# A change to a kernel

A Trainium2 kernel in raw Bass. Each change is traced through the code before it is run; then its result is given, and at the end why.

## The inputs

The reference program's inputs, by name, type and shape:

~~~text
L0_attn_x: float32 [8, 1024, 256]
L0_attn_Wq: float32 [16, 256, 16]
L0_attn_Wk: float32 [16, 256, 16]
L0_attn_Wv: float32 [16, 256, 16]
L0_ffn_Wg: float32 [256, 1024]
L0_ffn_bg: float32 [1024]
L0_ffn_Wu: float32 [256, 1024]
L0_ffn_bu: float32 [1024]
L0_ffn_Wd: float32 [1024, 256]
L0_ffn_bd: float32 [256]
L0_ffn_Wq: float32 [256, 512]
L0_ffn_keys: float32 [4, 64, 2, 64]
L0_ffn_down_embed: float32 [1024, 256]
L0_ffn_up_embed: float32 [1024, 256]
L1_attn_wq: float32 [128, 256]
L1_attn_wk: float32 [128, 256]
L1_attn_wv: float32 [128, 256]
L1_attn_wo: float32 [256, 128]
L1_ffn_Wm: float32 [256, 256]
L1_ffn_bm: float32 [256]
L1_ffn_expert_emb: float32 [32, 16]
L1_ffn_W1: float32 [16, 32, 128]
L1_ffn_b1: float32 [16, 128]
L1_ffn_W2: float32 [16, 128, 32]
L1_ffn_b2: float32 [16, 32]
L1_ffn_Wo: float32 [256, 256]
L1_ffn_bo: float32 [256]
~~~

## The kernel

This version passes the check below. Parts that the changes do not touch are left out, as marked.

~~~python
from contextlib import ExitStack
import numpy as np
import concourse.bass as bass
from concourse import mybir
F32 = mybir.dt.float32
BF16 = mybir.dt.bfloat16
F32R = mybir.dt.float32r
ALU = mybir.AluOpType
ACT = mybir.ActivationFunctionType
AX = mybir.AxisListType
P = 128
D = 256
DC = D // P
T = 1024
KT = T // P
BANK = 512
EPS = 1e-5
FAR = -1e30
def wait(engine, sem, value):
    if not isinstance(value, int) or value > 0:
        engine.wait_ge(sem, value)
# ... lines 22 to 42 left out
def ln_scales(nc, STATS, MEAN, RS, tag, loads=None, consts=None):
    with ExitStack() as ctx:
        VE, DM, SD, R0, R1 = (STATS[:, :, i] for i in (0, 3, 1, 4, 2))
# ... lines 46 to 83 left out
def causal_attention(nc, x, X, STATS, MEAN, RS, B, Wq, Wk, Wv, ident, identb):
    H, HS = Wq.shape[0], Wq.shape[2]
# ... lines 86 to 118 left out
        at = 6
# ... lines 120 to 141 left out
        total, spent, at, done = sum(w for _, w in pieces), 0.0, 0, 0.0
# ... lines 143 to 155 left out
        n, (g, c, _) = i // NG, GROUPS[i % NG]
# ... lines 157 to 168 left out
    with ExitStack() as ctx:
        def sb(name, shape, dt=F32):
            return ctx.enter_context(nc.sbuf_tensor(name, shape, dt))
        def sem(name):
            return ctx.enter_context(nc.semaphore(name))
# ... lines 174 to 178 left out
        XT = sb("xnT", [P, DC, T])
# ... lines 180 to 184 left out
        XN = sb("xn", [P, 2, D])
        M2 = sb("maxima", [P, HH, 2 * KT])
        NM = sb("row_max", [P, 2, G * KT])
        MP = sb("max_parts", [G * KT, 2, P], F32R)
        OS = sb("outT", [P, 2, BANK])
        RZ = sb("recip_sum", [P, 4, G])
        WS = [PT[:, 0, i, :].rearrange("p (c f h d) -> p c f d h", c=DC, f=2, h=HH) for i in range(2)]
        ON = OS[:, :, 0:4 * G * HS].rearrange("p a (t j d) -> p a t j d", t=4, j=G)
        F = [ctx.enter_context(nc.psum_tensor(f"front{i}", [P, BANK], F32)) for i in range(3)]
# ... lines 194 to 203 left out
        xn_ready = sem("xn_ready")
        front_done = sem("front_done")
        freed = {False: sem("front_free"), True: sem("front_free_act")}
        rounded = sem("rounded")
        masked = sem("masked")
# ... lines 209 to 304 left out
        def _(pe):
# ... lines 306 to 336 left out
            def score_rows(k, n, g, pr, i, e):
# ... lines 338 to 344 left out
                for a, (qt, kc) in enumerate(MAXB[i]):
                    diag = kc == qt // 4
                    at = (a + 1) * w
# ... lines 348 to 366 left out
            front = {"x": turn_x, "w": values, "p": project, "m": score_rows, "t": turn_maxima, "o": turn_out}
            def scores(i, pr):
# ... lines 369 to 373 left out
                bank = ST[pr]
                at = first_query(c, kt)
# ... lines 376 to 381 left out
            def weigh(i):
                n, (g, c, kt) = i // NG, GROUPS[i % NG]
                if i in MASKED:
                    pe.wait_ge(masked, MASKED.index(i) + 1)
                else:
                    pe.wait_ge(probs_ready, 2 * i + 2)
                if kt == 0:
                    wait(pe, out_ready, phase(i))
                at = first_query(c, kt)
                for j in range(G):
                    mm = nc.tensor.matmul(PV[32 * j:32 * (j + 1), at:BANK], V[:, n % 2, kt, (G * g + j) * HV:(G * g + j) * HV + 32],
                                          PT[:, i % NPT, j, at:BANK], start=(kt == 0), stop=(kt == 4 * c + 3),
                                          tile_position=(0, 32 * j))
                mm.then_inc(pv_done, 1)
# ... lines 396 to 403 left out
        def _(act):
# ... lines 405 to 420 left out
            def project(k, n, u):
                at, uses = (4 * n + u) % 3, (4 * n + u) // 3
# ... lines 423 to 425 left out
            def exponential(i, pr):
                g, c, kt = GROUPS[i % NG]
                at = first_query(c, kt)
# ... lines 429 to 431 left out
                nc.scalar.activation(PT[:, i % NPT, 2 * pr:2 * pr + 2, at:BANK], ST[pr][:, :, at:BANK], ACT.Exp,
                                     scale=SCALE).then_inc(probs_ready, 1)
# ... lines 434 to 439 left out
            front = {"x": turn_x, "w": values, "p": project}
# ... lines 441 to 447 left out
        def _(dve):
            nc.vector.memset(M2[:, :, :], -3e38)
            dve.drain()
            def norm(b, t):
                at = KT * b + t
                nc.vector.tensor_scalar(XN[:, t % 2, :], X[:, at, :], MEAN[:, at:at + 1], RS[:, at:at + 1],
                                        ALU.subtract, ALU.mult).then_inc(xn_ready, 1)
# ... lines 455 to 461 left out
            def project(k, n, u):
                dve.wait_ge(rounded, SPLITS.index(("p", n, u)) + 1)
                at = (4 * n + u) % 3
                nc.vector.tensor_tensor(PC[:, at, 1, :], F[k % 3][:, :], PC[:, at, 0, :].bitcast(F32), ALU.subtract)\
                  .then_inc(freed[False], 1)
            def row_max(k, n, g, pr, i, e):
                h = G * g + 2 * pr + e
                w, parts = width(*MAXB[i][0]), len(MAXB[i])
                dve.wait_ge(front_done, k + 1)
                at = [2 * qt + kc for qt, kc in MAXB[i]]
# ... lines 472 to 479 left out
            def turn_maxima(k, n, g):
# ... lines 481 to 485 left out
                nc.vector.scalar_tensor_tensor(out=MP[:, 1, :], in0=turned, scalar=-1.0, in1=MP[:, 0, :].bitcast(F32),
                                               op0=ALU.mult, op1=ALU.subtract).then_inc(freed[False], 1)
                dve.drain()
                dve.sem_inc(maxp_ready, 1)
            def add_out(k, ph):
                n, g, c = ph // 4, ph // 2 % 2, ph % 2
                b, hf = divmod(n, 2)
                dve.wait_ge(front_done, k + 1)
                o = F[k % 3][:, :].rearrange("p (t j e) -> p t j e", t=4, j=G)
                nc.vector.reciprocal(RZ[:, :, :], o[:, :, :, HS])
                dve.drain()
                nc.vector.tensor_tensor(ON[:, ph % 2], o[:, :, :, 0:HS], RZ[:, :, :].unsqueeze(3).to_broadcast([P, 4, G, HS]),
                                        ALU.mult).then_inc(freed[False], 1)
                dve.drain()
                cols = slice((hf * HH + g * G) * HS, (hf * HH + (g + 1) * G) * HS)
                tiles = slice(KT * b + 4 * c, KT * b + 4 * c + 4)
                nc.vector.tensor_tensor(X[:, tiles, cols], X[:, tiles, cols],
                                        ON[:, ph % 2].rearrange("p t j d -> p t (j d)"), ALU.add).then_inc(outs_added, 1)
                if (hf, g) == (1, 1):
                    dve.drain()
                    for t in range(4):
                        tile_stats(nc, X, STATS, KT * b + 4 * c + t)
            front = {"x": turn_x, "p": project, "m": row_max, "t": turn_maxima, "o": add_out}
# ... lines 509 to 511 left out
def expert_weights(nc, WQ, KY, DN, loaded, MT, DT, WQT, KB, ident):
    NK, _, H, KD = KY.shape
    NB = DN.shape[1]
    with ExitStack() as ctx:
# ... lines 516 to 520 left out
        with nc.Block() as block:
            @block.tensor
            def _(pe):
                pe.wait_ge(loaded, 16 * (DC + 3))
                n = 0
                for s, r in PAIRS:
                    wait(pe, copied, n - 1)
# ... lines 528 to 532 left out
                for s, r in PAIRS:
                    wait(pe, copied, n - 1)
                    nc.tensor.transpose(PS[n % 2][:, 0:NK],
                                        KY[:, s, 2 * r:2 * (r + 1), :].rearrange("k h n -> k (h n)"),
                                        ident[0:NK, 0:NK]).then_inc(filled, 1)
                    n += 1
                for c in range(DC):
                    wait(pe, copied, n)
                    for i, (s, r) in enumerate(PAIRS):
# ... lines 542 to 545 left out
                for b in range(NB):
                    wait(pe, copied, n - 1)
                    for c in range(DC):
                        mm = nc.tensor.transpose(PS[n % 2][:, c * P:(c + 1) * P],
                                                 DN[:, b, c * P:(c + 1) * P], ident[:, :])
# ... lines 551 to 553 left out
            def _(dve):
                nc.vector.memset(KB[:, :, :, :], 0.0)
                dve.drain()
# ... lines 557 to 561 left out
                for s, r in PAIRS:
                    dve.wait_ge(filled, n + 1)
                    nc.vector.tensor_copy(KB[0:KD, s, r, 0:NK], PS[n % 2][0:KD, 0:NK])
                    nc.vector.tensor_copy(KB[KD:P, s, r, NK:P], PS[n % 2][KD:P, 0:NK]).then_inc(copied, 1)
                    n += 1
                for c in range(DC):
                    dve.wait_ge(filled, n + 1)
                    nc.vector.tensor_copy(MT[:, c, :], PS[n % 2][:, :]).then_inc(copied, 1)
                    n += 1
                for b in range(NB):
                    dve.wait_ge(filled, n + 1)
                    nc.vector.tensor_copy(DT[:, :, b * P:(b + 1) * P],
                                          PS[n % 2][:, 0:D].rearrange("p (c e) -> p c e", c=DC)).then_inc(copied, 1)
                    n += 1
def expert_ffn(nc, X, STATS, MEAN, RS, B, Wg, bg, Wu, bu, Wd, bd, Wq, keys, down, up, ident):
    H, NK, _, KD = keys.shape
    NE = down.shape[0]
    NB = NE // P
    NR = NE // NK
    FF = Wg.shape[1]
    FB = FF // P
    TT = 4
# ... lines 584 to 589 stand in the diff
        def sem(name):
            return ctx.enter_context(nc.semaphore(name))
        MT = sb("sim_weights", [P, DC, 2 * H * NK])
        DT = sb("downT", [P, DC, NE])
        UP = sb("up_sb", [P, NB, D])
        wg = sb("wg_sb", [P, DC, FF])
        wu = sb("wu_sb", [P, DC, FF])
        wd = sb("wd_sb", [P, FB, D])
# ... lines 598 to 620 stand in the diff
        KY = early[0:NK, sizes[1]:sizes[2]].rearrange("p (s h n) -> p s h n", s=2, h=H)
        DN = early[:, sizes[2]:sizes[3]].rearrange("p (b d) -> p b d", b=NB)
        WQT = early2[:, 0:H * D].rearrange("p (s r d) -> p s r d", s=2, r=H // 2)
        KB = early2[:, H * D:H * (D + P)].rearrange("p (s r k) -> p s r k", s=2, r=H // 2)
        prep_in = sem("prep_in")
        def loads(sp):
            for c in range(DC):
                sp.dma_start(WQ[:, c, :, :], Wq[c * P:(c + 1) * P, :].rearrange("p (s n) -> p s n", s=2))\
                  .then_inc(prep_in, 16)
            for s in range(2):
# ... lines 631 to 633 left out
                sp.dma_start(dst, src).then_inc(weights_in, 16)
        moves = [(UP[:, :, :], up.rearrange("(b p) d -> p b d", p=P)),
                 (wg[:, :, :], Wg.rearrange("(c p) f -> p c f", p=P)),
                 (wu[:, :, :], Wu.rearrange("(c p) f -> p c f", p=P)),
                 (wd[:, :, :], Wd.rearrange("(b p) d -> p b d", p=P)),
                 (bdr[:, :], bd.rearrange("(a d) -> a d", a=1).to_broadcast([P, D]))]
        for b in range(FB):
            moves.append((bgc[:, b:b + 1], bg[b * P:(b + 1) * P].rearrange("(p a) -> p a", a=1)))
            moves.append((buc[:, b:b + 1], bu[b * P:(b + 1) * P].rearrange("(p a) -> p a", a=1)))
        ALL_IN = 16 * len(moves)
# ... lines 644 to 653 stand in the diff
        front_free = sem("front0_free")
        dg_done = sem("dg_done")
# ... lines 656 to 936 stand in the diff
    cos, sin = np.cos(ang), np.sin(ang)
    return (np.concatenate([cos, cos]).astype(np.float32), np.concatenate([-sin, sin]).astype(np.float32))
def rotary_attention(nc, X, STATS, MEAN, RS, B, Wq, Wk, Wv, Wo, cos_d, sin_d, ident):
    HD = Wq.shape[0]
    SCALE = 1.0 / float(np.sqrt(HD))
    UNITS = [("x", t) for t in range(KT)] + [("v", 0), ("r", 0, 0, 0), ("v", 1)] + \
            [("r", side, q, swapped) for side in range(2) for q in range(2) for swapped in range(2)][1:]
    UPB = len(UNITS)
    UNITS_AT = [range(0, 4), range(4, 8), range(8, 9), range(9, 11), range(11, 13), range(13, 14),
                range(14, 16), range(16, 17), range(17, 18), range(0), range(0)]
    with ExitStack() as ctx:
        def sb(name, shape, dt=F32):
            return ctx.enter_context(nc.sbuf_tensor(name, shape, dt))
        def sem(name):
            return ctx.enter_context(nc.semaphore(name))
# ... lines 952 to 954 left out
        COS = sb("cos_sb", [HD, T])
        SIN = sb("sin_sb", [HD, T])
        XN = sb("xn1", [P, KT, D])
        XT = sb("xnT1", [P, DC, T])
        QR = sb("q_turned", [HD, 2, T])
        KR = sb("k_turned", [HD, 2, T])
        RC = sb("rot_cos_part", [HD, BANK])
        RSN = sb("rot_sin_part", [HD, BANK])
        V = sb("values1", [P, 2, KT, HD])
        PQ = sb("probs", [P, 2, T])
# ... lines 965 to 967 left out
        NB = sb("neg_max1", [P, 2])
        ZS = sb("row_sum", [P, 4])
        RZ = sb("recip_sum1", [P, 4])
        F = [ctx.enter_context(nc.psum_tensor(f"front1_{i}", [P, BANK], F32)) for i in range(2)]
        SC = ctx.enter_context(nc.psum_tensor("scores1", [P, T], F32))
        TP = ctx.enter_context(nc.psum_tensor("turned1", [P, KT, P], F32))
        OP = ctx.enter_context(nc.psum_tensor("pv1", [P, BANK], F32))
        YP = ctx.enter_context(nc.psum_tensor("proj1", [P, BANK], F32))
        weights_in = sem("weights1_in")
        front_done = sem("front1_done")
        front_free = sem("front1_free")
        xn_ready = sem("xn1_ready")
# ... lines 980 to 999 left out
        def _(pe):
            pe.sem_inc(turned_done, 2)
            pe.sem_inc(pv_done, 2)
            pe.sem_inc(out_done, 2)
            pe.wait_ge(weights_in, 16 * 6)
            for i in range(4):
                pe.wait_ge(front_free, i + 1)
                for c in range(DC):
                    mm = nc.tensor.transpose(F[i % 2][:, c * P:(c + 1) * P], RAW[:, i, c * P:(c + 1) * P], ident[:, :])
                mm.then_inc(front_done, 1)
            pe.wait_ge(front_free, 4 + 2)
            def fill(b, u):
                k = 4 + UPB * b + u
                kind = UNITS[u][0]
                bank = F[u % 2]
                if kind == "x":
                    pe.wait_ge(xn_ready, KT * b + UNITS[u][1] + 1)
                if u == KT:
                    pe.wait_ge(front_free, k + 2)
                pe.wait_ge(front_free, k + 1)
# ... lines 1020 to 1078 left out
        def _(act):
# ... lines 1080 to 1082 left out
            with act.Fori(0, B) as b:
                for t in range(KT + 1):
# ... lines 1085 to 1090 left out
                    if t < KT:
                        act.wait_ge(max_ready, n + 1)
                        act.wait_ge(turned_done, n + 1)
                        nc.scalar.activation(PQ[:, t % 2, :], SC[:, :], ACT.Exp, bias=NB[:, t % 2:t % 2 + 1],
                                             scale=SCALE, accum_out=ZS[:, t % 4:t % 4 + 1]).then_inc(exp_done, 1)
# ... lines 1096 to 1100 left out
        def _(dve):
# ... lines 1102 to 1117 left out
            def norm(b, t):
                nc.vector.tensor_scalar(XN[:, t, :], X[:, KT * b + t, :], MEAN[:, bass.ds(KT * b + t, 1)],
                                        RS[:, bass.ds(KT * b + t, 1)], ALU.subtract, ALU.mult).then_inc(xn_ready, 1)
            def empty(b, par, u):
                dve.wait_ge(front_done, 4 + UPB * b + u + 1)
                kind = UNITS[u][0]
                bank = F[u % 2]
# ... lines 1125 to 1132 left out
                else:
                    _, side, q, swapped = UNITS[u]
                    tok = slice(q * BANK, (q + 1) * BANK)
# ... lines 1136 to 1186 left out
def mixture_ffn(nc, X, STATS, MEAN, RS, B, Wm, bm, emb, W1, b1, W2, b2, Wo, bo, out, ident):
    HD, E = emb.shape
    I = W1.shape[2]
    G = P // HD
    HC = D // P
    H = G * HC
    TT = 4
    TM = TT * P
    NM = B * KT // TT
# ... lines 1196 to 1198 left out
    GE, GGROUPS = 4, 4
    NG = NU // GE
    with ExitStack() as ctx:
        def sb(name, shape, dt=F32):
            return ctx.enter_context(nc.sbuf_tensor(name, shape, dt))
        def sem(name):
            return ctx.enter_context(nc.semaphore(name))
# ... lines 1206 to 1214 left out
        XN = sb("xn2", [P, TT, D])
        XT = sb("xnT2", [P, DC, TM])
# ... lines 1217 to 1226 left out
        RZ = sb("gate_recip", [P, TT, H])
        GH = sb("gelu_out", [I, 4, 2, TM])
        GS = sb("gates_spread", [P, GGROUPS, GE, TM])
# ... lines 1230 to 1246 left out
        xn_ready = sem("xn2_ready")
# ... lines 1248 to 1374 left out
            def hidden(m, par, u, first):
                hc, e = divmod(u, E)
                for p in range(2):
                    k = 2 * u + p
                    if k >= HPB:
                        pe.wait_ge(gelu_done, NP * m + k - HPB + 1)
                    elif not first:
                        held = next(i for i in range(NP - 1, 0, -1) if i % HPB == k)
                        pe.wait_ge(gelu_done, NP * m - NP + held + 1)
                    for j in range(2):
                        mm = nc.tensor.matmul(HP[k % HPB][:, j, :], w1s[:, e, :], HS[:, par, G * hc + 2 * p + j, :],
                                              start=True, stop=True)
                    mm.then_inc(a_done, 1)
# ... lines 1388 to 1431 left out
            def sum_up(m, par):
                pool.wait_ge(xn_ready, TT * (m + 1))
                xs = X[:, TT * m:TT * (m + 1), :]
                nc.gpsimd.tensor_tensor(xs, xs, bor[:, :].unsqueeze(1).to_broadcast([P, TT, D]), ALU.add)\
                  .then_inc(biased, 1)
                for u in range(NU):
                    hc, e = divmod(u, E)
                    n = NU * m + u
                    pool.wait_ge(y_ready, n + 2)
                    pool.wait_ge(y_added, n + 1)
                    if e == 0:
                        pool.sem_inc(y_added, 1)
                    else:
                        nc.gpsimd.tensor_tensor(CM[:, par, hc, :], CM[:, par, hc, :], Y[:, u % 2, :], ALU.add)\
                          .then_inc(y_added, 1)
# ... lines 1447 to 1476 left out
            def norm(m, half, _):
                for t in range(2 * half, 2 * half + 2):
                    nc.vector.tensor_scalar(XN[:, t, :], X[:, TT * m + t, :], MEAN[:, TT * m + t:TT * m + t + 1],
                                            RS[:, TT * m + t:TT * m + t + 1], ALU.subtract, ALU.mult).then_inc(xn_ready, 1)
# ... lines 1481 to 1504 left out
            def less_max(m, _, __):
                dve.drain()
                ls, m8 = flat(LS[:, :, :, :]), flat(M8[:, :, :, :])
                nc.vector.tensor_tensor(flat(LM[:, :, :, :]), ls, m8[:, :, 0:1].to_broadcast([P, TT * H, E]), ALU.subtract)\
                  .then_inc(lm_ready, 1)
                nc.vector.tensor_tensor(flat(MK[:, :, :, :]), ls, m8[:, :, 1:2].to_broadcast([P, TT * H, E]), ALU.is_ge)
# ... lines 1511 to 1518 left out
            def weigh(m, _, __):
                dve.drain()
                rz = RZ[:, :, :].rearrange("p t h -> p (t h)").unsqueeze(2)
                nc.vector.tensor_tensor(EXP[:, :, :].rearrange("p t (h e) -> p (t h) e", e=E), flat(EX[:, :, :, :]),
                                        rz.to_broadcast([P, TT * H, E]), ALU.mult).then_inc(gates_ready, 1)
# ... lines 1524 to 1597 left out
        X = ctx.enter_context(nc.sbuf_tensor("x_tiles", [P, NT, D], F32))
        MEAN = ctx.enter_context(nc.sbuf_tensor("ln_mean", [P, NT], F32))
        RS = ctx.enter_context(nc.sbuf_tensor("ln_rstd", [P, NT], F32))
        STATS = ctx.enter_context(nc.sbuf_tensor("ln_stats", [P, NT, 6], F32))
        ident = ctx.enter_context(nc.sbuf_tensor("ident", [P, P], F32))
# ... lines 1603 to 1630 left out
    shape = inputs["L0_attn_x"].shape
# ... lines 1632 to 1638 left out
~~~

## The check

Each version is built for the chip and then run in the instruction-level simulator with its race detector on. The run must end, and the outputs must be finite and agree with the reference within bounds. A version can fail by a data race, a semaphore race, a deadlock, NaN or inf, wrong values, a read of memory that it has not written, or a refusal by the build. The simulator fills memory that was never written with NaN and refuses most reads of bytes that still belong to an earlier tile.

## Change 1, to the kernel above

~~~diff
--- before.py
+++ after.py
@@ -584,6 +584,7 @@
     TM = TT * P
     NM = B * KT // TT
     TOPK = 8
+    ND = NB + FB
     with ExitStack() as ctx:
         def sb(name, shape, dt=F32):
             return ctx.enter_context(nc.sbuf_tensor(name, shape, dt))
@@ -598,23 +599,22 @@
         bgc = sb("bg_col", [P, FB])
         buc = sb("bu_col", [P, FB])
         bdr = sb("bd_rows", [P, D])
-        XN = sb("xn0", [P, TT, D])
-        XT = sb("xnT0", [P, DC, TM])
-        SM = sb("sims", [P, TT, 2, H, NK])
+        XN = sb("xn0", [P, 2, D])
+        XT = sb("xnT0", [P, 2, DC, TM])
+        SM = sb("sims", [P, 2, TT, 2, H, NK])
         A = sb("pair_sums", [P, H, NE])
-        E = sb("pair_exp", [P, 2, NE])
         S = sb("expert_weight", [P, TT, NE])
         SD = sb("silu_down", [P, NB, TM])
         GS = sb("silu_gate", [P, 2, TM])
         HT = sb("hiddenT", [P, FB, TM])
-        TOP = sb("top_sims", [P, 2, H, TOPK])
-        C = sb("candidates", [P, H, TOPK, TOPK])
-        T8 = sb("top_pairs", [P, 2, H, TOPK])
-        TD = sb("top_less_max", [P, H, TOPK])
-        E8 = sb("top_exp", [P, H, TOPK])
-        NMX = sb("neg_max", [P, 2, H])
-        RZ = sb("recip_z", [P, H])
-        SUM = sb("weight_sum", [P, 1])
+        T8 = sb("top_pairs", [P, TT * H, TOPK])
+        TD = sb("top_less_max", [P, TT * H, TOPK])
+        E8 = sb("top_exp", [P, TT * H, TOPK])
+        NMX = sb("neg_max", [P, TT * H])
+        RZ = sb("recip_z", [P, TT * H])
+        SUM = sb("weight_sum", [P, TT])
+        C = A[:, H - 1, :].rearrange("p (g a b) -> p g a b", a=TOPK, b=TOPK)
+        TOP = A[:, H - 2, 0:2 * TT * H * TOPK].rearrange("p (s g a) -> p s g a", s=2, a=TOPK)
         early, early2 = HT[:, :, :].rearrange("p f t -> p (f t)"), S[:, :, :].rearrange("p t e -> p (t e)")
         sizes = np.cumsum([0, DC * 2 * H * KD, 2 * H * KD, NB * D])
         WQ = early[:, sizes[0]:sizes[1]].rearrange("p (c s n) -> p c s n", c=DC, s=2)
@@ -644,10 +644,8 @@
         weights_in = sem("weights0_in")
         ln_scales(nc, STATS, MEAN, RS, "f0", loads)
         expert_weights(nc, WQ, KY, DN, prep_in, MT, DT, WQT, KB, ident)
-        F = [ctx.enter_context(nc.psum_tensor(f"front0_{i}", [P, BANK], F32)) for i in range(2)]
         R = [ctx.enter_context(nc.psum_tensor(f"dense{i}", [P, BANK], F32)) for i in range(4)]
-        UB = OB = R[2:4]
-        SP = ctx.enter_context(nc.psum_tensor("weightT", [P, NB, P], F32))
+        E = [ctx.enter_context(nc.psum_tensor(f"pair_exp{i}", [P, NE], F32)) for i in range(2)]
         biased = sem("biased")
         xn_ready = sem("xn0_ready")
         front_done = sem("front0_done")
@@ -656,281 +654,346 @@
         dg_free = sem("dg_free")
         u_done = sem("u_done")
         h_done = sem("h_done")
-        t8_ready = sem("t8_ready")
+        td_ready = sem("td_ready")
         e8_ready = sem("e8_ready")
+        rz_ready = sem("rz_ready")
         a_ready = sem("a_ready")
-        a_free = sem("a_free")
         e_ready = sem("e_ready")
-        e_free = sem("e_free")
-        tiles_begun = sem("tiles_begun")
+        masked = sem("pairs_masked")
+        s_begun = sem("s_begun")
+        summed = sem("pairs_summed")
         s_ready = sem("s_ready")
         st_done = sem("st_done")
         w_ready = sem("w_ready")
         out_done = sem("out_done")
         out_free = sem("out_free")
         block = ctx.enter_context(nc.Block())
-        EXPS_AT = {5: (2, range(0, 2)), 9: (2, range(2, 4)), 11: (3, range(0, 2)), 13: (3, range(2, 4))}
+        def front_at(m, kind, t):
+            return 2 * TT * m + TT * kind + t + 1
+        def ring(m):
+            units = []
+            for t in range(TT):
+                units += [("w", m, t, a) for a in range(2)]
+                if m + 2 < NM:
+                    units += [("xs"[t // 2], m + 2, 2 * (t % 2) + i, 0) for i in range(2)]
+            return units
         @block.tensor
         def _(pe):
             pe.wait_ge(weights_in, ALL_IN)
-            def turn_xn(m, t):
-                k = 2 * TT * m + t
+            def turn_xn(bank, m, t):
                 pe.wait_ge(xn_ready, TT * m + t + 1)
-                pe.wait_ge(front_free, k + 1)
                 for c in range(DC):
-                    mm = nc.tensor.transpose(F[t % 2][:, c * P:(c + 1) * P], XN[:, t, c * P:(c + 1) * P], ident[:, :])
+                    mm = nc.tensor.transpose(bank[:, c * P:(c + 1) * P], XN[:, t % 2, c * P:(c + 1) * P], ident[:, :])
                 mm.then_inc(front_done, 1)
-            def similarities(m, t):
-                k = 2 * TT * m + TT + t
-                pe.wait_ge(front_free, 2 * TT * m + t + 3)
-                pe.wait_ge(front_free, k + 1)
+            def similarities(bank, m, t):
+                pe.wait_ge(front_free, front_at(m, 0, t))
                 for c in range(DC):
-                    mm = nc.tensor.matmul(F[t % 2][:, :], XT[:, c, t * P:(t + 1) * P], MT[:, c, :],
+                    mm = nc.tensor.matmul(bank[:, :], XT[:, m % 2, c, t * P:(t + 1) * P], MT[:, c, :],
                                           start=(c == 0), stop=(c == DC - 1))
                 mm.then_inc(front_done, 1)
+            def turn_weights(bank, m, t, a):
+                pe.wait_ge(s_ready, m + 1)
+                for e in range(4):
+                    mm = nc.tensor.transpose(bank[:, e * P:(e + 1) * P],
+                                             S[:, t, (4 * a + e) * P:(4 * a + e + 1) * P], ident[:, :])
+                mm.then_inc(st_done, 1)
+            def consumed(unit):
+                kind, m, t, a = unit
+                if kind == "w":
+                    pe.wait_ge(w_ready, 2 * (TT * m + t) + a + 1)
+                else:
+                    pe.wait_ge(front_free, front_at(m, "xs".index(kind), t))
+            def ring_unit(m, j):
+                units = ring(m)
+                if j < 2:
+                    pe.wait_ge(dg_free, ND * (m + 1) - 1 + j)
+                else:
+                    consumed(units[j - 2])
+                kind, n, t, a = units[j]
+                if kind == "w":
+                    turn_weights(R[j % 2], n, t, a)
+                elif kind == "x":
+                    turn_xn(R[j % 2], n, t)
+                else:
+                    similarities(R[j % 2], n, t)
             def dense(m):
-                pe.wait_ge(front_free, 2 * TT * m + TT + 2)
+                pe.wait_ge(front_free, front_at(m, 0, TT - 1))
                 for e in range(NB):
-                    if e < 2:
-                        pe.wait_ge(dg_free, (NB + FB) * m + e + 1)
+                    if e < 2 and m == 0:
+                        pe.wait_ge(front_free, front_at(1, 1, 2 + e))
+                    elif e < 2:
+                        consumed(ring(m - 1)[-2 + e])
                     elif e < 4:
-                        pe.wait_ge(out_free, TT * m + e - 1)
+                        wait(pe, out_free, TT * (m - 1) + e + 1)
                     else:
-                        pe.wait_ge(dg_free, (NB + FB) * m + e - 1)
+                        pe.wait_ge(dg_free, ND * m + e - 3)
                     for c in range(DC):
-                        mm = nc.tensor.matmul(R[e % 4][:, :], DT[:, c, e * P:(e + 1) * P], XT[:, c, :],
+                        mm = nc.tensor.matmul(R[e % 4][:, :], DT[:, c, e * P:(e + 1) * P], XT[:, m % 2, c, :],
                                               start=(c == 0), stop=(c == DC - 1))
                     mm.then_inc(dg_done, 1)
                 for f in range(FB):
-                    pe.wait_ge(dg_free, (NB + FB) * m + NB + (f - 1 if f < 2 else f + 1))
+                    pe.wait_ge(dg_free, ND * m + (5 + f if f < 2 else NB + f - 1))
                     for c in range(DC):
-                        mm = nc.tensor.matmul(R[f % 2][:, :], wg[:, c, f * P:(f + 1) * P], XT[:, c, :],
+                        mm = nc.tensor.matmul(R[f % 2][:, :], wg[:, c, f * P:(f + 1) * P], XT[:, m % 2, c, :],
                                               start=(c == 0), stop=(c == DC - 1))
                     mm.then_inc(dg_done, 1)
                     if f < 2:
-                        pe.wait_ge(dg_free, (NB + FB) * m + NB + f + 1)
-                    pe.wait_ge(h_done, FB * m + f + 1)
+                        pe.wait_ge(dg_free, ND * m + 7 + f)
+                    else:
+                        pe.wait_ge(h_done, FB * m + f - 1)
                     for c in range(DC):
-                        mm = nc.tensor.matmul(UB[f % 2][:, :], wu[:, c, f * P:(f + 1) * P], XT[:, c, :],
+                        mm = nc.tensor.matmul(R[2 + f % 2][:, :], wu[:, c, f * P:(f + 1) * P], XT[:, m % 2, c, :],
                                               start=(c == 0), stop=(c == DC - 1))
                     mm.then_inc(u_done, 1)
-            def turn_weights(m, t):
-                pe.wait_ge(s_ready, TT * m + t + 1)
-                pe.wait_ge(w_ready, TT * m + t + 1)
-                for e in range(NB):
-                    mm = nc.tensor.transpose(SP[:, e, :], S[:, t, e * P:(e + 1) * P], ident[:, :])
-                mm.then_inc(st_done, 1)
             def mlp_out(m, t):
-                if t == 0:
-                    pe.wait_ge(h_done, FB * (m + 1) + 2)
-                pe.wait_ge(out_free, TT * m + t + 1)
+                if t < 2:
+                    pe.wait_ge(h_done, FB * (m + 1))
+                else:
+                    pe.wait_ge(out_free, TT * m + t - 1)
                 for f in range(FB):
-                    nc.tensor.matmul(OB[t % 2][:, 0:D], HT[:, f, t * P:(t + 1) * P], wd[:, f, :],
+                    nc.tensor.matmul(R[2 + t % 2][:, 0:D], HT[:, f, t * P:(t + 1) * P], wd[:, f, :],
                                      start=(f == 0), stop=False)
             def experts_out(m, t):
-                pe.wait_ge(w_ready, TT * m + t + 2)
+                pe.wait_ge(w_ready, 2 * (TT * m + t + 1))
                 for e in range(NB):
-                    mm = nc.tensor.matmul(OB[t % 2][:, 0:D], SD[:, e, t * P:(t + 1) * P], UP[:, e, :],
+                    mm = nc.tensor.matmul(R[2 + t % 2][:, 0:D], SD[:, e, t * P:(t + 1) * P], UP[:, e, :],
                                           start=False, stop=(e == NB - 1))
                 mm.then_inc(out_done, 1)
-            def outputs(m, following):
-                front = {(turn_weights, 0): [(turn_xn, 0), (turn_xn, 1)], (mlp_out, 0): [(turn_xn, 2), (turn_xn, 3)],
-                         (experts_out, 0): [(similarities, 0), (similarities, 1)],
-                         (mlp_out, 1): [(similarities, 2), (similarities, 3)]}
-                steps = [(turn_weights, 0)]
+            def outputs(m):
+                per = len(ring(m)) // TT
                 for t in range(TT):
-                    steps += [(mlp_out, t)] + ([(turn_weights, t + 1)] if t + 1 < TT else []) + [(experts_out, t)]
-                for step, t in steps:
-                    for part, tile in front.get((step, t), ()) if following is not None else ():
-                        part(following, tile)
-                    step(m, t)
-            for t in range(TT):
-                turn_xn(0, t)
-            for t in range(TT):
-                similarities(0, t)
-            if NM > 1:
-                with pe.Fori(0, NM - 1) as m:
-                    dense(m)
-                    outputs(m, m + 1)
-            dense(NM - 1)
-            outputs(NM - 1, None)
+                    ring_unit(m, per * t)
+                    ring_unit(m, per * t + 1)
+                    mlp_out(m, t)
+                    for j in range(2, per):
+                        ring_unit(m, per * t + j)
+                    experts_out(m, t)
+            for k in range(4 * TT):
+                m, kind, t = k // (2 * TT), k // TT % 2, k % TT
+                if k >= 2:
+                    pe.wait_ge(front_free, k - 1)
+                (turn_xn, similarities)[kind](R[k % 2], m, t)
+            for m in range(NM):
+                dense(m)
+                outputs(m)
         @block.gpsimd
         def _(pool):
             pool.wait_ge(weights_in, ALL_IN)
-            with pool.Fori(0, NM) as m:
+            def pair_sums(m):
+                for t in range(TT):
+                    pool.wait_ge(front_free, front_at(m, 1, t))
+                    for h in range(H):
+                        k = H * (TT * m + t) + h
+                        if (t, h) == (0, H - 2):
+                            pool.wait_ge(td_ready, m + 1)
+                        wait(pool, masked, k - H + 1)
+                        nc.gpsimd.tensor_tensor(A[:, h, :].rearrange("p (i j) -> p i j", i=NR),
+                                                SM[:, m % 2, t, 0, h, 0:NR].unsqueeze(2).to_broadcast([P, NR, NK]),
+                                                SM[:, m % 2, t, 1, h, :].unsqueeze(1).to_broadcast([P, NR, NK]),
+                                                ALU.add).then_inc(a_ready, 1)
+            def add_bias(m):
                 pool.wait_ge(xn_ready, TT * (m + 1))
-                xs = X[:, bass.ds(TT * m, TT), :]
+                xs = X[:, TT * m:TT * (m + 1), :]
                 nc.gpsimd.tensor_tensor(xs, xs, bdr[:, :].unsqueeze(1).to_broadcast([P, TT, D]), ALU.add).then_inc(biased, 1)
-                for t in range(TT):
-                    pool.wait_ge(front_free, 2 * TT * m + TT + t + 3)
-                    for h in range(H):
-                        pool.wait_ge(a_free, H * TT * m + H * t + h + 1)
-                        nc.gpsimd.tensor_tensor(A[:, h, :].rearrange("p (i j) -> p i j", i=NR),
-                                                SM[:, t, 0, h, 0:NR].unsqueeze(2).to_broadcast([P, NR, NK]),
-                                                SM[:, t, 1, h, :].unsqueeze(1).to_broadcast([P, NR, NK]),
-                                                ALU.add).then_inc(a_ready, 1)
+            pair_sums(0)
+            for m in range(NM):
+                add_bias(m)
+                if m + 1 < NM:
+                    pair_sums(m + 1)
         @block.scalar
         def _(act):
             act.wait_ge(weights_in, ALL_IN)
-            act.sem_inc(front_free, 2)
-            act.sem_inc(dg_free, 2)
-            def front(m):
+            def copy_front(bank, m, kind, t):
+                act.wait_ge(front_done, front_at(m, kind, t))
+                if kind == 0:
+                    nc.scalar.activation(XT[:, m % 2, :, t * P:(t + 1) * P],
+                                         bank[:, 0:D].rearrange("p (c t) -> p c t", c=DC), ACT.Copy)\
+                      .then_inc(front_free, 1)
+                else:
+                    if m >= 2:
+                        act.wait_ge(a_ready, H * TT * (m - 1))
+                        act.wait_ge(td_ready, m - 1)
+                    nc.scalar.activation(SM[:, m % 2, t, :, :, :], bank[:, :], ACT.Copy).then_inc(front_free, 1)
+            def silus(m):
+                for n in range(ND):
+                    act.wait_ge(dg_done, ND * m + n + 1)
+                    if n < NB:
+                        nc.scalar.activation(SD[:, n, :], R[n % 4][:, :], ACT.Silu).then_inc(dg_free, 1)
+                    else:
+                        f = n - NB
+                        wait(act, h_done, FB * m + f - 1)
+                        nc.scalar.activation(GS[:, f % 2, :], R[f % 2][:, :], ACT.Silu, bias=bgc[:, f:f + 1])\
+                           .then_inc(dg_free, 1)
+            def exps(m, t):
+                if t == 0:
+                    act.wait_ge(td_ready, m + 1)
+                    nc.scalar.activation(E8[:, :, :], TD[:, :, :], ACT.Exp).then_inc(e8_ready, 1)
+                T = TT * m + t
+                for h in range(H):
+                    act.wait_ge(a_ready, H * T + h + 1)
+                    if h < 2:
+                        wait(act, summed, 3 * (T - 1) + h + 2)
+                    elif h == 2:
+                        act.wait_ge(s_begun, T + 1)
+                    else:
+                        act.wait_ge(summed, 3 * T + 1)
+                    nc.scalar.activation(E[h % 2][:, :], A[:, h, :], ACT.Exp, bias=NMX[:, H * t + h:H * t + h + 1])\
+                       .then_inc(e_ready, 1)
+                    if h == 1:
+                        act.wait_ge(masked, H * T + 1)
+                        act.wait_ge(rz_ready, m + 1)
+                        wait(act, st_done, 2 * (TT * (m - 1) + t + 1))
+                        nc.scalar.activation(S[:, t, :], E[0][:, :], ACT.Copy, scale=RZ[:, H * t:H * t + 1])\
+                           .then_inc(s_begun, 1)
+            for k in range(4 * TT):
+                copy_front(R[k % 2], k // (2 * TT), k // TT % 2, k % TT)
+            silus(0)
+            for t in range(TT):
+                exps(0, t)
+            for m in range(NM):
+                units = ring(m)
                 for t in range(TT):
-                    act.wait_ge(front_done, 2 * TT * m + t + 1)
-                    nc.scalar.activation(XT[:, :, t * P:(t + 1) * P],
-                                         F[t % 2][:, 0:D].rearrange("p (c t) -> p c t", c=DC), ACT.Copy)\
-                      .then_inc(front_free, 1)
-                for t in range(TT):
-                    act.wait_ge(front_done, 2 * TT * m + TT + t + 1)
-                    if not isinstance(m, int):
-                        act.wait_ge(a_ready, H * TT * (m - 1) + H * (t + 1))
-                    nc.scalar.activation(SM[:, t, :, :, :], F[t % 2][:, :], ACT.Copy).then_inc(front_free, 1)
-            def silu_block(m, n):
-                act.wait_ge(dg_done, (NB + FB) * m + n + 1)
-                if n < NB:
-                    nc.scalar.activation(SD[:, n, :], R[n % 4][:, :], ACT.Silu).then_inc(dg_free, 1)
-                else:
-                    f = n - NB
-                    act.wait_ge(h_done, FB * m + f + 1)
-                    nc.scalar.activation(GS[:, f % 2, :], R[f % 2][:, :], ACT.Silu, bias=bgc[:, f:f + 1])\
-                       .then_inc(dg_free, 1)
-            def exps(m, t, heads):
-                if heads[0] == 0:
-                    act.wait_ge(t8_ready, TT * m + t + 1)
-                    nc.scalar.activation(E8[:, :, :], TD[:, :, :], ACT.Exp).then_inc(e8_ready, 1)
-                for h in heads:
-                    k = H * (TT * m + t) + h
-                    act.wait_ge(a_ready, k + 1)
-                    act.wait_ge(e_free, k + 1)
-                    nc.scalar.activation(E[:, h % 2, :], A[:, h, :], ACT.Exp, bias=NMX[:, t % 2, h:h + 1])\
-                       .then_inc(e_ready, 1)
-            def first_half(m):
-                for n in range(NB + FB):
-                    silu_block(m, n)
-                    if n in EXPS_AT:
-                        exps(m, *EXPS_AT[n])
-            def second_half(m):
-                front(m)
-                for t in range(2):
-                    exps(m, t, range(H))
-            second_half(0)
-            if NM > 1:
-                with act.Fori(0, NM - 1) as m:
-                    first_half(m)
-                    second_half(m + 1)
-            first_half(NM - 1)
+                    if m + 1 < NM:
+                        exps(m + 1, t)
+                    for j, (kind, n, tile, _) in enumerate(units):
+                        if kind != "w" and j // 4 == t:
+                            copy_front(R[j % 2], n, "xs".index(kind), tile)
+                if m + 1 < NM:
+                    silus(m + 1)
         @block.vector
         def _(dve):
             dve.wait_ge(weights_in, ALL_IN)
-            dve.sem_inc(h_done, 2)
-            dve.sem_inc(a_free, H)
-            dve.sem_inc(e_free, 2)
-            dve.sem_inc(w_ready, 1)
-            dve.sem_inc(out_free, 2)
-            def norm(m):
-                for t in range(TT):
-                    nc.vector.tensor_scalar(XN[:, t, :], X[:, TT * m + t, :], MEAN[:, bass.ds(TT * m + t, 1)],
-                                            RS[:, bass.ds(TT * m + t, 1)], ALU.subtract, ALU.mult)\
-                      .then_inc(xn_ready, 1)
-            def tops(m, t):
-                dve.wait_ge(front_free, 2 * TT * m + TT + t + 3)
-                dve.sem_inc(tiles_begun, 1)
+            def norm(m, t):
+                if t >= 2:
+                    dve.wait_ge(front_done, front_at(m, 0, t - 2))
+                elif m:
+                    dve.wait_ge(front_done, front_at(m - 1, 0, t + 2))
+                at = TT * m + t
+                nc.vector.tensor_scalar(XN[:, t % 2, :], X[:, at, :], MEAN[:, at:at + 1], RS[:, at:at + 1],
+                                        ALU.subtract, ALU.mult).then_inc(xn_ready, 1)
+            def top_sims(m, t):
+                wait(dve, masked, H * TT * m)
+                dve.wait_ge(front_free, front_at(m, 1, t))
                 for s in range(2):
                     for h in range(H):
-                        nc.vector.max(TOP[:, s, h, :], SM[:, t, s, h, :])
-                dve.drain()
-                nc.vector.tensor_tensor(C[:, :, :, :], TOP[:, 0, :, :].unsqueeze(3).to_broadcast([P, H, TOPK, TOPK]),
-                                        TOP[:, 1, :, :].unsqueeze(2).to_broadcast([P, H, TOPK, TOPK]), ALU.add)
-                dve.drain()
-                top = T8[:, t % 2, :, :]
-                for h in range(H):
-                    nc.vector.max(top[:, h, :], C[:, h, :, :].rearrange("p a b -> p (a b)"))
-                dve.drain()
-                nc.vector.tensor_scalar(NMX[:, t % 2, :], top[:, :, 0], -1.0, None, ALU.mult)
-                nc.vector.tensor_tensor(TD[:, :, :], top, top[:, :, 0:1].to_broadcast([P, H, TOPK]), ALU.subtract)
-                dve.drain()
-                dve.sem_inc(t8_ready, 1)
-            def top_sum(m, t):
-                dve.wait_ge(e8_ready, TT * m + t + 1)
-                nc.vector.tensor_reduce(RZ[:, :], E8[:, :, :], AX.X, ALU.add)
-                dve.drain()
-                nc.vector.reciprocal(RZ[:, :], RZ[:, :])
-                dve.drain()
-            def choose(m, t, h):
-                top = T8[:, t % 2, :, :]
-                dve.wait_ge(e_ready, H * (TT * m + t) + h + 1)
-                nc.vector.scalar_tensor_tensor(out=E[:, h % 2, :], in0=A[:, h, :], scalar=top[:, h, TOPK - 1:TOPK],
-                                               in1=E[:, h % 2, :], op0=ALU.is_ge, op1=ALU.mult).then_inc(a_free, 1)
-                dve.drain()
-                if h == 0:
-                    nc.vector.tensor_scalar(S[:, t, :], E[:, 0, :], RZ[:, 0:1], None, ALU.mult).then_inc(e_free, 1)
-                else:
-                    nc.vector.scalar_tensor_tensor(out=S[:, t, :], in0=E[:, h % 2, :], scalar=RZ[:, h:h + 1],
-                                                   in1=S[:, t, :], op0=ALU.mult, op1=ALU.add,
-                                                   accum_out=SUM[:, :] if h == H - 1 else None)\
-                      .then_inc(e_free, 1)
-                if h < H - 1:
-                    return
-                dve.drain()
-                nc.vector.tensor_scalar(SUM[:, :], SUM[:, :], -1.0, float(H), ALU.mult, ALU.add)
-                dve.drain()
-                nc.vector.tensor_tensor(S[:, t, NE - 1:NE], S[:, t, NE - 1:NE], SUM[:, :], ALU.add).then_inc(s_ready, 1)
+                        nc.vector.max(TOP[:, s, H * t + h, :], SM[:, m % 2, t, s, h, :])
+            def candidates(m):
+                dve.drain()
+                shape = [P, TT * H, TOPK, TOPK]
+                nc.vector.tensor_tensor(C[:, :, :, :], TOP[:, 0, :, :].unsqueeze(3).to_broadcast(shape),
+                                        TOP[:, 1, :, :].unsqueeze(2).to_broadcast(shape), ALU.add)
+                dve.drain()
+            def top_pairs(m, t):
+                for g in range(H * t, H * (t + 1)):
+                    nc.vector.max(T8[:, g, :], C[:, g, :, :].rearrange("p a b -> p (a b)"))
+            def less_max(m):
+                dve.drain()
+                nc.vector.tensor_scalar(NMX[:, :], T8[:, :, 0], -1.0, None, ALU.mult)
+                nc.vector.tensor_tensor(TD[:, :, :], T8[:, :, :], T8[:, :, 0:1].to_broadcast([P, TT * H, TOPK]), ALU.subtract)
+                dve.drain()
+                dve.sem_inc(td_ready, 1)
             def hidden(m, f):
                 dve.wait_ge(u_done, FB * m + f + 1)
-                dve.wait_ge(dg_free, (NB + FB) * m + NB + f + 3)
-                nc.vector.scalar_tensor_tensor(out=HT[:, f, :], in0=UB[f % 2][:, :], scalar=buc[:, f:f + 1],
+                dve.wait_ge(dg_free, ND * m + NB + f + 1)
+                nc.vector.scalar_tensor_tensor(out=HT[:, f, :], in0=R[2 + f % 2][:, :], scalar=buc[:, f:f + 1],
                                                in1=GS[:, f % 2, :], op0=ALU.add, op1=ALU.mult).then_inc(h_done, 1)
-            def weigh(m, t):
-                tok = slice(t * P, (t + 1) * P)
-                dve.wait_ge(st_done, TT * m + t + 1)
-                nc.vector.tensor_tensor(SD[:, :, tok], SP[:, :, :], SD[:, :, tok], ALU.mult).then_inc(w_ready, 1)
+            def top_sum(m):
+                dve.wait_ge(e8_ready, m + 1)
+                nc.vector.tensor_reduce(RZ[:, :], E8[:, :, :], AX.X, ALU.add)
+                dve.drain()
+                nc.vector.reciprocal(RZ[:, :], RZ[:, :]).then_inc(rz_ready, 1)
+                dve.wait_ge(rz_ready, m + 1)
+            def mask(m, t, h):
+                T = TT * m + t
+                dve.wait_ge(e_ready, H * T + h + 1)
+                nc.vector.scalar_tensor_tensor(out=E[h % 2][:, :], in0=A[:, h, :],
+                                               scalar=T8[:, H * t + h, TOPK - 1:TOPK], in1=E[h % 2][:, :],
+                                               op0=ALU.is_ge, op1=ALU.mult).then_inc(masked, 1)
+            def sum_up(m, t, h):
+                T = TT * m + t
+                dve.wait_ge(masked, H * T + h + 1)
+                if h == 1:
+                    dve.wait_ge(s_begun, T + 1)
+                else:
+                    dve.wait_ge(summed, 3 * T + h - 1)
+                nc.vector.scalar_tensor_tensor(out=S[:, t, :], in0=E[h % 2][:, :], scalar=RZ[:, H * t + h:H * t + h + 1],
+                                               in1=S[:, t, :], op0=ALU.mult, op1=ALU.add,
+                                               accum_out=SUM[:, t:t + 1] if h == H - 1 else None).then_inc(summed, 1)
+            def choose(m, t):
+                mask(m, t, 0)
+                for h in range(1, H):
+                    mask(m, t, h)
+                    sum_up(m, t, h)
+            def rest_to_last(m):
+                dve.drain()
+                nc.vector.tensor_scalar(SUM[:, :], SUM[:, :], -1.0, float(H), ALU.mult, ALU.add)
+                dve.drain()
+                nc.vector.tensor_tensor(S[:, :, NE - 1], S[:, :, NE - 1], SUM[:, :], ALU.add).then_inc(s_ready, 1)
+            def weigh(m, t, a):
+                dve.wait_ge(st_done, 2 * (TT * m + t) + a + 1)
+                dve.wait_ge(dg_free, ND * m + NB)
+                part = SD[:, 4 * a:4 * a + 4, t * P:(t + 1) * P]
+                j = [u[1:] for u in ring(m)].index((m, t, a))
+                nc.vector.tensor_tensor(part, R[j % 2][:, :].rearrange("p (e t) -> p e t", e=4), part, ALU.mult)\
+                  .then_inc(w_ready, 1)
             def add(m, t):
                 if t == 0:
                     dve.wait_ge(biased, m + 1)
                 dve.wait_ge(out_done, TT * m + t + 1)
-                nc.vector.tensor_tensor(X[:, TT * m + t, :], X[:, TT * m + t, :], OB[t % 2][:, 0:D], ALU.add)\
+                nc.vector.tensor_tensor(X[:, TT * m + t, :], X[:, TT * m + t, :], R[2 + t % 2][:, 0:D], ALU.add)\
                   .then_inc(out_free, 1)
-            def first_half(m, last):
-                if not last:
-                    norm(m + 1)
-                tops(m, 2)
-                top_sum(m, 2)
-                choose(m, 2, 0)
-                choose(m, 2, 1)
-                tops(m, 3)
-                for f in range(0, FB, 2):
+            def first_half(m):
+                tops = m + 1 < NM
+                for t in range(TT) if tops else ():
+                    top_sims(m + 1, t)
+                for f in range(FB):
                     hidden(m, f)
-                    hidden(m, f + 1)
-                    if f == 2:
-                        top_sum(m, 3)
-                    if f < FB - 2:
-                        for h in ((2, 3), (0, 1), (2, 3))[f // 2]:
-                            choose(m, 2 if f == 0 else 3, h)
-            def second_half(m, following):
-                route = [[] for _ in range(2 * TT)]
-                if following is not None:
-                    route = [[(tops, 0), (top_sum, 0)], [(choose, 0, 0)], [(choose, 0, 1)], [(choose, 0, 2), (choose, 0, 3)],
-                             [(tops, 1), (top_sum, 1)], [(choose, 1, 0)], [(choose, 1, 1)], [(choose, 1, 2), (choose, 1, 3)]]
-                steps = [(weigh, 0), (weigh, 1), (add, 0), (weigh, 2), (add, 1), (weigh, 3), (add, 2), (add, 3)]
-                for (step, t), parts in zip(steps, route):
-                    step(m, t)
-                    for part, *which in parts:
-                        part(following, *which)
+                    if tops and f == 0:
+                        candidates(m + 1)
+                    if tops and 0 < f <= TT:
+                        top_pairs(m + 1, f - 1)
+                    if tops and f == TT:
+                        less_max(m + 1)
+                    if m + 2 < NM and f >= FB - 2:
+                        norm(m + 2, f - (FB - 2))
+            def second_half(m):
+                more = m + 1 < NM
+                if more:
+                    top_sum(m + 1)
+                for t in range(TT):
+                    weigh(m, t, 0)
+                    weigh(m, t, 1)
+                    if t:
+                        add(m, t - 1)
+                    if t == 1 and m + 2 < NM:
+                        norm(m + 2, 2)
+                        norm(m + 2, 3)
+                    if more:
+                        choose(m + 1, t)
+                if more:
+                    rest_to_last(m + 1)
+                add(m, TT - 1)
                 dve.drain()
                 for t in range(TT):
                     tile_stats(nc, X, STATS, TT * m + t)
-            norm(0)
-            for t in range(2):
-                tops(0, t)
-                top_sum(0, t)
-                for h in range(H):
-                    choose(0, t, h)
-            if NM > 1:
-                with dve.Fori(0, NM - 1) as m:
-                    first_half(m, False)
-                    second_half(m, m + 1)
-            first_half(NM - 1, True)
-            second_half(NM - 1, None)
+            for m in range(2):
+                for t in range(TT):
+                    norm(m, t)
+            for t in range(TT):
+                top_sims(0, t)
+            candidates(0)
+            for t in range(TT):
+                top_pairs(0, t)
+            less_max(0)
+            first_half(0)
+            top_sum(0)
+            for t in range(TT):
+                choose(0, t)
+            rest_to_last(0)
+            second_half(0)
+            for m in range(1, NM):
+                first_half(m)
+                second_half(m)
 def rotation_tables(T, hd):
     inv_freq = (1.0 / np.float32(10000.0) ** (np.arange(0, hd, 2, dtype=np.float32) / np.float32(hd))).astype(np.float32)
     ang = np.maximum(np.arange(T, dtype=np.float32) - 1, 0)[None, :] * inv_freq[:, None]
~~~

### Trace

1. The diff, hunk by hunk.
 - `ND = NB + FB` is added.
 - `XN` shrinks to 2 slots; `XT` and `SM` gain a leading parity of 2. SBUF `E` goes. `T8`, `TD`, `E8`, `NMX`, `RZ` cover all `TT * H` groups, `SUM` all `TT` tiles. `C` and `TOP` become views of `A[:, H - 1]` and `A[:, H - 2]`.
 - PSUM `F` and `SP` go; `R` keeps 4 tensors, and `E` is two PSUM tensors `[P, NE]`.
 - Semaphores `td_ready`, `rz_ready`, `masked`, `s_begun`, `summed` replace `t8_ready`, `a_free`, `e_free`, `tiles_begun`.
 - TensorE: front work and weight turns share R[0] and R[1] through `ring`; loops are unrolled.
 - Pool: `pair_sums` is separated from `add_bias`.
 - ScalarE: `copy_front`, `silus`, `exps`, the last with a copy into `S`.
 - VectorE: routing is batched per m, with a new startup order.

2. Constants. `turn_weights` takes blocks 4a..4a+3 for a in 0, 1, so NB = 8 and NE = 1024. The old `((2, 3), (0, 1), (2, 3))[f // 2]` under `f < FB - 2` fits FB = 8, so ND = 16. `choose` and the head pairs give H = 4. NM = B*8//4 = 2B, at least 2.

3. Does it fit? PSUM: `R` takes 4 banks and each `E[i]` is 4096 bytes, 2 banks, so 8 in all, the Trainium skill's "PSUM — Partial Sum Buffer" count. SBUF per partition: XN -2048, XT +4096, SM +8192, E -8192, TOP -256, C -1024, T8 +256, TD and E8 +384 each, plus under 100 bytes of small tiles: about +1.9 KiB. The total cannot be formed; growth is small. `C` needs 16*64 = 1024 elements, exactly one head of `A`; `TOP` needs 256. Pool touches only SBUF (`A`, `SM`, `X`, `bdr`), so `E` in PSUM raises no Pool access. `mask` and `sum_up` each have one PSUM tensor input, `E`.

4. Are R[0] and R[1] handed over correctly at the start? k = 0..15 alternates banks; k waits `front_free >= k - 1`, the copy of k-2. `dense(0)` waits front_at(1,1,2+e) = 15+e, the copies of k = 14 and 15. Closed by those values.

5. Dense banks. e = 4 waits dg_free 16m+1, the silu of e = 0. e = 2 with m = 1 waits out_free 3, the add of tile 2, last user of R[2]. Gate f = 0 waits 16m+5 (silu of e = 4), f = 2 waits 16m+9 (silu of gate 0). Up f = 0 waits 16m+7 (silu of e = 6), f = 2 waits h_done 8m+1. Each names the last reader.

6. Ring. Unit 0 waits dg_free 16(m+1)-1, the silu of gate 6, in R[0]; unit 1 waits 16(m+1). Unit j waits for the consumer of j-2. For m = 0 with NM > 2 the order is w, w, x0, x1, w, w, x2, x3, then s tiles, so `front_done` still counts as front_at says. `weigh` finds its bank with `u[1:]` index (m, t, a); front units carry m+2, so they cannot match.

7. XN, XT and SM reuse. norm(m,2) waits the turn of tile 0; norm(1,0) waits front_at(0,0,2) = 3. XT of m+2 is written after `front_done` of turns issued behind dense(m), and the Trainium skill's "TensorE: Matmul & The Clock Gate" says matmuls complete in program order. SM of m waits a_ready 16(m-1) and td_ready m-1, both readers of m-2.

8. Exps. For T, E[0] at h = 0 waits summed 3(T-1)+2, the sum of head 2; E[1] waits 3(T-1)+3, the sum of head 3. h = 2 waits s_begun T+1; h = 3 waits summed 3T+1. Each follows the last reader. The scaled copy waits masked 4T+1 and the older turn of `S`.

9. Aliases on `A`. Pool at t = 0, h = 2 waits td_ready m+1, so `TOP` and `C` of m are read before heads 2 and 3 are written. In the other direction, `top_sims(m, t)` opens with `wait(dve, masked, H * TT * m)`: all 16 masks of the previous m must be done before `TOP` overwrites head 2. For m = 0 the value is 0 and the helper skips it. For m = 1 it is 16. The memory is protected; the question is who raises `masked` to 16, and when.

10. The only increment of `masked` is in `mask`, run by VectorE itself within `choose`. VectorE's startup order is norms of m = 0, 1; `top_sims(0, t)`; `candidates(0)`; `top_pairs`; `less_max(0)`; `first_half(0)`; `top_sum(0)`; `choose(0, t)`. Inside `first_half(0)`, `tops = m + 1 < NM` is 1 < NM, true for NM >= 2. Its first call is `top_sims(1, 0)`, which waits masked >= 16. At that point no `choose` has run, so `masked` is 0.

11. Could another line release it? No `dve.sem_inc(masked, ...)` or other engine's increment is in this fully printed block. The sixteen masks of m = 0 stand behind the waiting instruction on the same in-order VectorE stream. Thus VectorE waits for its own later work. In a later trip, first_half(1) asks for masked 32 before top_sims(2), and second_half(0) has by then run choose(1, 0..3), giving 32. Only the startup order breaks the rule, and every run passes through it.

12. The others around the stall. Pool finishes pair_sums(0) tile 0 (td_ready is 1) and stops at tile 1, h = 0 on masked 1. ScalarE passes silus of NB, gates 0 and 1, then gate 2 waits h_done 1, which needs `hidden(0, 0)`, also behind the stuck wait. TensorE stops at up f = 2 on h_done 1. No engine can advance.

13. Any earlier fault? Before the stall VectorE drains between `TOP`, `C`, `T8` and `TD`, and Pool writes heads 0 and 1 only until td_ready. `SD` and `GS` have first-use waits of 0 or PE's counts. Nothing printed fails before the stall. The forecast is a hang at `top_sims(1, 0)` in `first_half(0)`, certain on every schedule.

Verdict before the run: it deadlocks (chance of passing: 3 in 100).

### Result

The version deadlocked.

~~~text
DeadlockException: Deadlock detected!
simulate(): machine quiescent with 45 timeline(s) still parked — deadlock:
  core 0 I-18216: parked on SemWait { wait: SyncWait { sync_type: semaphore, id: 155, ant_name: Some("h_done"), wait_mode: sem_ge_imm, wait_value: Some(1), wait_reg: None }, receive_overhead_ns: 29 }
  core 0 I-21722: parked on SemWait { wait: SyncWait { sync_type: semaphore, id: 161, ant_name: Some("pairs_masked"), wait_mode: sem_ge_imm, wait_value: Some(1), wait_reg: None }, receive_overhead_ns: 35 }
[cut]
~~~

## Trying a fix

Steps 10 to 12 found it: `pairs_masked` 1 is Pool's second tile, `h_done` 1 likely gate 2 or up 2; the rest is cut. `choose(0, t)` must precede `first_half(0)`, and ScalarE's `exps(0, t)` must precede `silus(0)`, whose gate 2 needs `hidden(0, 0)`.

~~~diff
--- before.py
+++ after.py
@@ -848,7 +848,7 @@
             for k in range(4 * TT):
                 copy_front(R[k % 2], k // (2 * TT), k // TT % 2, k % TT)
-            silus(0)
             for t in range(TT):
                 exps(0, t)
+            silus(0)
             for m in range(NM):
                 units = ring(m)
@@ -986,9 +986,9 @@
                 top_pairs(0, t)
             less_max(0)
-            first_half(0)
             top_sum(0)
             for t in range(TT):
                 choose(0, t)
             rest_to_last(0)
+            first_half(0)
             second_half(0)
             for m in range(1, NM):
~~~

With 16 masks issued before `top_sims(1, 0)`, its wait for 16 can pass. The startup exponentials need Pool's sums and VectorE's masks, but no silu, so both engines follow the order of later trips. Counts and space stay the same. The remaining risk is a race or wrong value in the ring, the `A` views or PSUM `E`, which the hang hid; the recounted waits for later trips appear to close. Chance of passing: 82 in 100.

The patched version passed the check.

The run confirms that the reordered startup ends within bounds; the patched version was not run on a chip. The patch cures the fault and keeps every wait. It gives up the chance for the first silus and `hidden(0, f)` to run ahead of `choose(0, t)`. The "must" of the try is too strict: `choose(0, t)` has to precede `top_sims(1, t)`, not all of `first_half(0)`. By the printed waits a change on VectorE alone would also do: the `hidden(0, f)` calls first, then `top_sum(0)` and `choose(0, t)`, then `top_sims(1, t)`; `silus(0)` could then stay ahead of `exps(0, t)`. Neither hunk was run alone. By the code, the VectorE hunk alone would hang: `top_sum(0)` would wait for the exponential `E8` behind `silus(0)`, whose gate 2 waits for `hidden(0, 0)` behind `choose(0, t)`.

## Why change 1 failed

The deciding rule comes from the code: an in-order stream cannot pass a wait for a count when an increment that the count needs can only come from behind that wait. Before the change `TOP` and `C` had their own buffers, so `tops` waited for no mask, and both engines already ran the first tiles' routing ahead of their `first_half(0)`. The Trainium skill's "Debugging Trainium Hangs" lists unsatisfiable semaphore waits as a cause of hangs, so a chip would hang too (not run).

The trace in hindsight. The forecast was right, and steps 9 to 11 decided it: the threshold of 16, the sole incrementer `mask`, and `choose` placed after `first_half(0)`. Step 11's count of 32 for `top_sims(2, t)` holds, so only the startup order was at fault, as the passing run with reordered calls on VectorE and ScalarE bears out. The failing run left the reuse checks of steps 5 to 8 beyond the stall unexercised; the patched version went past it and showed no second fault.

To carry over. When a change batches work for the next block and guards a reused buffer with a count of the previous block, walk the startup order and confirm that the increments making up that count can all come while the first wait stands. Those of the waiting engine itself must be ahead of the wait, and no increment, on any engine, may depend on work behind it.
